# A change to a kernel

A Trainium2 kernel in Tile for eight cores. Each change is traced through the code before it is run; then its result is given, and at the end why.

## The inputs

From the reference program:

~~~python
kernel_name = 'mk_seq_postln_d1_jaxref_r8_49c361'
_drawn_inputs = setup_float32
def setup_float32(seed: int=0):
    np.random.seed(seed)
    _w = jnp.asarray
    def _L0_attn_setup():
        import jax, jax.numpy as jnp
        import numpy as np
        N_HEAD = 16
        N_EMBED = 256
        N_BLOCK = 256
        THETA = 10000.0
        def _rope_cos_sin(n_head, head_dim):
            freqs = THETA ** (-(jnp.arange(0, head_dim, 2, dtype=jnp.float32) / head_dim))
            t = jnp.arange(n_head, dtype=jnp.float32)
            ang = jnp.outer(t, freqs)
            return (jnp.cos(ang)[None, :, None, :], jnp.sin(ang)[None, :, None, :])
        def _apply_rope(x, cos, sin):
            B, H, T, hd = x.shape
            xp = x.reshape(B, H, T, hd // 2, 2)
            a, b = (xp[..., 0], xp[..., 1])
            out = jnp.stack([a * cos - b * sin, a * sin + b * cos], axis=-1)
            return out.reshape(B, H, T, hd)
        key = jax.random.key(0)
        ks = jax.random.split(key, 5)
        E = N_EMBED
        x = jax.random.normal(ks[0], (2, 256, E), dtype=jnp.float32)
        s = 1.0 / np.sqrt(E)
        w_attn = jax.random.normal(ks[1], (E, 3 * E), dtype=jnp.float32) * s
        b_attn = jnp.zeros((3 * E,), dtype=jnp.float32)
        w_proj = jax.random.normal(ks[2], (E, E), dtype=jnp.float32) * s
        b_proj = jnp.zeros((E,), dtype=jnp.float32)
        return {'x': x, 'w_attn': w_attn, 'b_attn': b_attn, 'w_proj': w_proj, 'b_proj': b_proj}
    _L0_attn_in = _L0_attn_setup()
    def _L0_ffn_setup():
        import jax, jax.numpy as jnp
        import numpy as np
        D_MODEL = 256
        FFN = 512
        N_EXPERTS = 8
        TOP_K = 2
        key = jax.random.key(0)
        k1, k2, k3, k4 = jax.random.split(key, 4)
        scale = 0.02
        hidden_states = jax.random.normal(k1, (4, 128, D_MODEL), dtype=jnp.float32)
        router_w = jax.random.normal(k2, (N_EXPERTS, D_MODEL), dtype=jnp.float32) * scale
        ws = jax.random.normal(k3, (N_EXPERTS, 2 * FFN, D_MODEL), dtype=jnp.float32) * scale
        w2s = jax.random.normal(k4, (N_EXPERTS, D_MODEL, FFN), dtype=jnp.float32) * scale
        return {'hidden_states': hidden_states, 'router_w': router_w, 'ws': ws, 'w2s': w2s}
    _L0_ffn_in = _L0_ffn_setup()
    _d = {'L0_attn_x': _L0_attn_in['x'], 'L0_attn_w_attn': _L0_attn_in['w_attn'], 'L0_attn_b_attn': _L0_attn_in['b_attn'], 'L0_attn_w_proj': _L0_attn_in['w_proj'], 'L0_attn_b_proj': _L0_attn_in['b_proj'], 'L0_ffn_router_w': _L0_ffn_in['router_w'], 'L0_ffn_ws': _L0_ffn_in['ws'], 'L0_ffn_w2s': _L0_ffn_in['w2s']}
    _x0 = _d['L0_attn_x']
    _d['L0_attn_x'] = jax.random.normal(jax.random.fold_in(jax.random.key(0), 1), (4, 512, 256), dtype=_x0.dtype)
    del _x0
    return _d
def setup_float32(seed=0):
    import zlib
    import numpy as np
    out = dict(_drawn_inputs(seed))
    spreads = {'L0_attn_b_attn': (0.0, 0.751), 'L0_attn_b_proj': (0.0, 0.1)}
    factors = {'L0_ffn_router_w': 3.812, 'L0_ffn_ws': 3.319, 'L0_ffn_w2s': 3.322}
    for name, (base, spread) in spreads.items():
        noise = np.random.default_rng([zlib.crc32(name.encode()), seed]).standard_normal(out[name].shape)
        drawn = base * np.exp(spread * noise) if base else spread * noise
        out[name] = jnp.asarray(drawn.astype(out[name].dtype))
    for name, factor in factors.items():
        out[name] = (out[name] * factor).astype(out[name].dtype)
    return out
def setup_inputs():
    return {k: jnp.asarray(v).astype(jnp.bfloat16) for k, v in setup_float32(0).items()}
~~~

## The kernel

This version passes the check below.

~~~python
from contextlib import ExitStack
import concourse.bass as bass
from concourse import mybir
BF = mybir.dt.bfloat16
FH = mybir.dt.float16
F32 = mybir.dt.float32
U32 = mybir.dt.uint32
I32 = mybir.dt.int32
ALU = mybir.AluOpType
AX = mybir.AxisListType
ACTF = mybir.ActivationFunctionType
NEG = -1.0e30
EPS = 1e-5
LIM2 = 75.0 * 75.0
H, HD, E, D, T, CAP = 16, 16, 8, 256, 512, 64
def input_shard_spec():
    return {"L0_attn_x": (("core_a", "core_b"), None, None)}
def layernorm(nc, work, dst, src, mhalf):
    stats = work.tile([128, 6], F32, name="stats", tag="stats")
    mv = work.tile([128, 2], F32, name="mv", tag="mv")
    rs = work.tile([128, 1], F32, name="rs", tag="rs")
    nc.vector.bn_stats(stats[:], src)
    nc.vector.bn_aggr(mv[:], stats[:])
    nc.vector.tensor_scalar(rs[:], mv[:, 1:2], EPS, None, op0=ALU.add)
    nc.gpsimd.tensor_tensor(rs[:], rs[:], mhalf[:], op=ALU.pow)
    nc.vector.tensor_scalar(dst, src, mv[:, 0:1], rs[:], op0=ALU.subtract, op1=ALU.mult)
    return rs
class Banks:
    def __init__(self, pool, banks):
        self.pool, self.banks, self.n = pool, banks, 0
    def tile(self, shape, dtype, name, tag=None):
        bank = self.banks[self.n % len(self.banks)]
        self.n += 1
        return self.pool.tile(shape, dtype, name=f"{name}_b{bank}_{self.n}", offset=2048 * bank)
def safe_path(nc, ins, pools, g, res):
    const, work, psS, psM, psO = pools
    x, w_attn, b_attn = ins["L0_attn_x"], ins["L0_attn_w_attn"], ins["L0_attn_b_attn"]
    id_b, ones, brow, wp, rw_sb = g["id_b"], g["ones"], g["brow"], g["wp"], g["rw_sb"]
    wsT, w2T, mhalf, wa = g["wsT"], g["w2T"], g["mhalf"], g["wa"]
    x_sb = const.tile([128, 4, D], BF, name="x_sb")
    h_sp = g["h_sp"]
    for pos, blk in enumerate((h_sp, 1 - h_sp, 3 - h_sp, 2 + h_sp)):
        nc.sync.dma_start(out=x_sb[:, pos, :], in_=x[0, bass.ds(blk * 128, 128), :])
    id_f = const.tile([128, 128], F32, name="id_f")
    nc.gpsimd.tensor_copy(id_f[:], id_b[:])
    rwT = const.tile([128, 2, E], F32, name="rwT_s")
    p = psM.tile([128, 2, E], BF, name="pm", tag="pm")
    for k in range(2):
        nc.tensor.transpose(p[:, k, :], rw_sb[:, k * 128:(k + 1) * 128], id_b[0:E, 0:E])
    nc.vector.tensor_copy(rwT[:], p[:])
    wq_aug = const.tile([128, H, 32], BF, name="wq_aug")
    wk_aug = const.tile([128, H, 32], BF, name="wk_aug")
    nc.vector.memset(wq_aug[:], 0.0)
    nc.vector.memset(wk_aug[:], 0.0)
    ba = b_attn[:].rearrange("(o t h d) -> o t h d", o=1, t=3, h=H)
    nc.sync.dma_start(out=wq_aug[0:1, :, 0:HD], in_=ba[:, 0])
    nc.sync.dma_start(out=wk_aug[0:1, :, 0:HD], in_=ba[:, 1])
    dmask = const.tile([128, 128], BF, name="dmask_s")
    nc.gpsimd.memset(dmask[:], 0.0)
    nc.gpsimd.affine_select(out=dmask[:], in_=dmask[:], pattern=[[-1, 128]], base=0,
                            channel_multiplier=1, compare_op=ALU.is_ge, fill=NEG)
    iota8 = const.tile([128, E], F32, name="iota8")
    nc.gpsimd.iota(iota8[:], pattern=[[1, E]], base=0, channel_multiplier=0,
                   allow_small_or_imprecise_dtypes=True)
    nc.vector.memset(wk_aug[0:1, :, 16:17], 1.0)
    nc.vector.memset(wk_aug[32:33, :, 17:18], 1.0)
    nc.vector.memset(wk_aug[64:65, :, 18:19], 1.0)
    nc.vector.memset(wq_aug[32:33, :, 17:18], 1.0)
    nc.vector.memset(wq_aug[64:65, :, 18:19], 1.0)
    aug_k = const.tile([128, T], BF, name="aug_k")
    aug_q = const.tile([128, 2, 128], BF, name="aug_q")
    nc.vector.memset(aug_k[:], 0.0)
    nc.vector.memset(aug_q[:], 0.0)
    nc.vector.memset(aug_k[0:1, :], 1.0)
    nc.vector.memset(aug_q[0:1, :, :], 1.0)
    nc.vector.memset(aug_q[32:33, 0, :], 1.0)
    nc.vector.memset(aug_q[64:65, 1, :], 1.0)
    flag = const.tile([128, 2, 128], BF, name="flag")
    nc.vector.memset(flag[:], 0.0)
    nc.vector.memset(flag[32:33, 0, :], NEG)
    nc.vector.memset(flag[64:65, 1, :], NEG)
    h_v = g["h_v"]
    flag2 = flag[:].rearrange("p a b -> p (a b)")
    nc.vector.tensor_copy(aug_k[32:33, 128:256], flag2[32:33, bass.ds(h_v * 128, 128)])
    nc.vector.tensor_copy(aug_k[64:65, 384:512], flag2[64:65, bass.ds(h_v * 128, 128)])
    wq = const.tile([128, 2, H, 32], BF, name="wq")
    wk = const.tile([128, 2, H, 32], BF, name="wk")
    nc.vector.memset(wq[:], 0.0)
    nc.vector.memset(wk[:], 0.0)
    for k in range(2):
        nc.vector.tensor_copy(wq[:, k, :, 0:HD], wa[:, k, 0:D].rearrange("p (h d) -> p h d", h=H))
        nc.vector.tensor_copy(wk[:, k, :, 0:HD], wa[:, k, D:2 * D].rearrange("p (h d) -> p h d", h=H))
    xT = const.tile([128, 2, T], BF, name="xT_s")
    for pos in range(4):
        p = psM.tile([128, 2, 128], BF, name="pm", tag="pm")
        for k in range(2):
            nc.tensor.transpose(p[:, k, :], x_sb[:, pos, k * 128:(k + 1) * 128], id_b[:])
        nc.vector.tensor_copy(xT[:, :, pos * 128:(pos + 1) * 128], p[:])
    kT = const.tile([128, 4, T], BF, name="kT_s")
    qT = const.tile([128, 4, 2, 128], BF, name="qT_s")
    xq = xT[:].rearrange("p k (s two t) -> p k s two t", s=2, two=2)
    for c in range(4):
        p = psM.tile([128, T], F32, name="pm", tag="pm")
        for k in range(2):
            nc.tensor.matmul(p[:], wk[:, k, 4 * c:4 * c + 4, :], xT[:, k, :], start=k == 0, stop=False)
        nc.tensor.matmul(p[:], wk_aug[:, 4 * c:4 * c + 4, :], aug_k[:], start=False, stop=True)
        nc.vector.tensor_copy(kT[:, c, :], p[:])
        p = psM.tile([128, 2, 128], F32, name="pm", tag="pm")
        for k in range(2):
            nc.tensor.matmul(p[:], wq[:, k, 4 * c:4 * c + 4, :], xq[:, k, :, 0, :], start=k == 0, stop=False)
        nc.tensor.matmul(p[:], wq_aug[:, 4 * c:4 * c + 4, :], aug_q[:], start=False, stop=True)
        nc.vector.tensor_copy(qT[:, c], p[:])
    v = const.tile([128, 4, H, 17], BF, name="v_s")
    nc.vector.memset(v[:], 16.0)
    for pos in range(4):
        p = psM.tile([128, H, HD], F32, name="pm", tag="pm")
        for k in range(2):
            nc.tensor.matmul(p[:], xT[:, k, pos * 128:(pos + 1) * 128], wa[:, k, 2 * D:3 * D],
                             start=k == 0, stop=False)
        nc.tensor.matmul(p[:], ones[:], brow[:, 2 * D:3 * D], start=False, stop=True)
        nc.vector.tensor_copy(v[:, pos, :, 0:HD], p[:])
    def attention(s):
        n = 2 * (s + 1)
        diag = 2 * s
        negm = work.tile([128, H, 32], BF, name="negm", tag="negm")
        nc.vector.memset(negm[:], 0.0)
        qa = work.tile([128, 4, 128], BF, name="qa", tag="qa")
        o = psO.tile([128, H, 17], F32, name="po", tag="po")
        for c in range(4):
            for half in range(2):
                p = psS.tile([128, 2, 512], F32, name="ps", tag="ps")
                for jj in range(2):
                    r = slice(32 * (2 * half + jj), 32 * (2 * half + jj) + 32)
                    nc.tensor.matmul(p[:, jj, 0:n * 128], qT[r, c, s, :], kT[r, c, 0:n * 128],
                                     start=True, stop=True)
                for jj in range(2):
                    nc.tensor.matmul(p[:, jj, diag * 128:(diag + 1) * 128], id_b[:], dmask[:],
                                     start=False, stop=True, skip_group_check=True)
                hh = 4 * c + 2 * half
                nc.vector.tensor_reduce(negm[:, hh:hh + 2, 16:17], p[:, :, 0:n * 128], axis=AX.X,
                                        op=ALU.max, negate=True)
            p = psM.tile([128, 128], BF, name="pm", tag="pm")
            nc.tensor.transpose(p[:], negm[:, 4 * c:4 * c + 4, :], id_b[:])
            nc.vector.tensor_tensor(qa[:, c, :], p[:], qT[:, c, s, :], op=ALU.add)
        for c in range(4):
            for half in range(2):
                p = psS.tile([128, 2, 512], F32, name="ps", tag="ps")
                for b in range(n):
                    for jj in range(2):
                        r = slice(32 * (2 * half + jj), 32 * (2 * half + jj) + 32)
                        nc.tensor.matmul(p[:, jj, b * 128:(b + 1) * 128], kT[r, c, b * 128:(b + 1) * 128],
                                         qa[r, c, :], start=True, stop=True)
                hh = 4 * c + 2 * half
                pT = work.tile([128, 2, 4, 128], BF, name="pT_s", tag="pT_s")
                nc.scalar.activation(pT[:, :, 0:n, :].rearrange("p h b q -> p h (b q)"), p[:, :, 0:n * 128], ACTF.Exp)
                nc.gpsimd.affine_select(out=pT[:, :, diag, :], in_=pT[:, :, diag, :],
                                        pattern=[[0, 2], [1, 128]], base=0, channel_multiplier=-1,
                                        compare_op=ALU.is_ge, fill=0.0)
                for jj in range(2):
                    for b in range(n):
                        nc.tensor.matmul(o[:, hh + jj, :], pT[:, jj, b, :], v[:, b, hh + jj, :],
                                         start=b == 0, stop=b == n - 1)
        rec = work.tile([128, H, 1], F32, name="rec_s", tag="rec_s")
        nc.vector.reciprocal(rec[:], o[:, :, 16:17])
        on = work.tile([128, H, HD], BF, name="on_s", tag="on_s")
        nc.vector.tensor_tensor(on[:], o[:, :, 0:HD], rec[:].to_broadcast([128, H, HD]), op=ALU.mult)
        oT = work.tile([128, 2, 128], BF, name="oT_s", tag="oT_s")
        p = psM.tile([128, 2, 128], BF, name="pm", tag="pm")
        for k in range(2):
            nc.tensor.transpose(p[:, k, :], on[:, 8 * k:8 * k + 8, :], id_b[:])
        nc.vector.tensor_copy(oT[:], p[:])
        y = psM.tile([128, D], F32, name="pm", tag="pm")
        nc.tensor.matmul(y[:], id_b[:], x_sb[:, 2 * s, :], start=True, stop=False)
        nc.tensor.matmul(y[:], ones[:], brow[:, 3 * D:4 * D], start=False, stop=False)
        for k in range(2):
            nc.tensor.matmul(y[:], oT[:, k, :], wp[:, k, :], start=False, stop=k == 1)
        return y
    x2 = const.tile([128, 2, D], F32, name="x2_s")
    x2T = const.tile([128, 2, 2, 128], BF, name="x2T_s")
    comb = const.tile([128, 2, E], F32, name="comb_s")
    acc = const.tile([128, 2, D], F32, name="acc_s")
    def post(s, y):
        layernorm(nc, work, x2[:, s, :], y[:], mhalf)
        p = psM.tile([128, 2, 128], F32, name="pm", tag="pm")
        for k in range(2):
            nc.tensor.transpose(p[:, k, :], x2[:, s, k * 128:(k + 1) * 128], id_f[:])
        x2f = work.tile([128, 2, 128], F32, name="x2f_s", tag="x2f_s")
        nc.vector.tensor_copy(x2T[:, :, s, :], p[:])
        nc.vector.tensor_copy(x2f[:], p[:])
        lg = psM.tile([128, E], F32, name="pm", tag="pm")
        for k in range(2):
            nc.tensor.matmul(lg[:], x2f[:, k, :], rwT[:, k, :], start=k == 0, stop=k == 1)
        ls = work.tile([128, E], F32, name="ls_s", tag="ls_s")
        nc.vector.tensor_copy(ls[:], lg[:])
        top = work.tile([128, 8], F32, name="top_s", tag="top_s")
        idx = work.tile([128, 8], U32, name="idx_s", tag="idx_s")
        idf = work.tile([128, 2], F32, name="idf_s", tag="idf_s")
        nc.vector.max_with_indices(top[:], idx[:], ls[:])
        nc.vector.tensor_copy(idf[:], idx[:, 0:2])
        dl = work.tile([128, 1], F32, name="dl_s", tag="dl_s")
        w = work.tile([128, 2], F32, name="w_s", tag="w_s")
        nc.vector.tensor_tensor(dl[:], top[:, 0:1], top[:, 1:2], op=ALU.subtract)
        nc.scalar.activation(dl[:], dl[:], ACTF.Tanh, scale=0.5)
        nc.vector.tensor_scalar(w[:, 0:1], dl[:], 0.5, 0.5, op0=ALU.mult, op1=ALU.add)
        nc.vector.tensor_scalar(w[:, 1:2], dl[:], -0.5, 0.5, op0=ALU.mult, op1=ALU.add)
        c2 = work.tile([128, E], F32, name="c2_s", tag="c2_s")
        nc.vector.tensor_scalar(comb[:, s, :], iota8[:], idf[:, 0:1], w[:, 0:1], op0=ALU.is_equal, op1=ALU.mult)
        nc.vector.tensor_scalar(c2[:], iota8[:], idf[:, 1:2], w[:, 1:2], op0=ALU.is_equal, op1=ALU.mult)
        nc.vector.tensor_tensor(comb[:, s, :], comb[:, s, :], c2[:], op=ALU.add)
    def moe(e, s):
        p = psS.tile([128, 2, 4, 128], F32, name="ps", tag="ps")
        for gu in range(2):
            for i in range(4):
                for k in range(2):
                    nc.tensor.matmul(p[:, gu, i, :], wsT(e, k, 4 * gu + i),
                                     x2T[:, k, s, :], start=k == 0, stop=k == 1)
        sg = work.tile([128, 4, 128], BF, name="sg_s", tag="sg_s")
        nc.scalar.activation(sg[:], p[:, 0], ACTF.Silu)
        hT = work.tile([128, 4, 128], BF, name="hT_s", tag="hT_s")
        nc.vector.tensor_tensor(hT[:], p[:, 1], sg[:], op=ALU.mult)
        y = psO.tile([128, D], F32, name="po", tag="po")
        for i in range(4):
            nc.tensor.matmul(y[:], hT[:, i, :], w2T(e, i), start=i == 0, stop=i == 3)
        prev = x2[:, s, :] if e == 0 else acc[:, s, :]
        nc.vector.scalar_tensor_tensor(acc[:, s, :], y[:], comb[:, s, e:e + 1], prev, op0=ALU.mult, op1=ALU.add)
    for s in range(2):
        post(s, attention(s))
    for s in range(2):
        for e in range(E):
            moe(e, s)
    for s in range(2):
        layernorm(nc, work, res[:, s, :], acc[:, s, :], mhalf)
def kernel(tc, ins, outs):
    nc = tc.nc
    x = ins["L0_attn_x"]
    w_attn, b_attn = ins["L0_attn_w_attn"], ins["L0_attn_b_attn"]
    w_proj, b_proj = ins["L0_attn_w_proj"], ins["L0_attn_b_proj"]
    rw, ws, w2s = ins["L0_ffn_router_w"], ins["L0_ffn_ws"], ins["L0_ffn_w2s"]
    out = outs[0]
    with ExitStack() as st:
        const = st.enter_context(tc.sbuf_pool(name="const", bufs=1))
        work = st.enter_context(tc.sbuf_pool(name="work", bufs=2))
        big = st.enter_context(tc.sbuf_pool(name="big", bufs=8))
        psum = st.enter_context(tc.psum_pool(name="psum", bufs=1))
        st.enter_context(tc.manual_schedule())
        def bank(b, shape, dtype, name):
            return psum.tile(shape, dtype, name=name, offset=2048 * b)
        x_nat = const.tile([128, 4, D], BF, name="x_nat")
        nc.sync.dma_start(out=x_nat[:], in_=x[0].rearrange("(n p) d -> p n d", p=128))
        wa = const.tile([128, 2, 3 * D], BF, name="wa")
        wav = w_attn[:, :].rearrange("(k p) f -> p k f", p=128)
        nc.scalar.dma_start(out=wa[:, :, 0:2 * D], in_=wav[:, :, 0:2 * D])
        brow = const.tile([128, 4 * D], BF, name="brow")
        rw_sb = const.tile([E, D], BF, name="rw_sb")
        nc.sync.dma_start(out=rw_sb[:], in_=rw[:, :])
        wp = const.tile([128, 2, D], BF, name="wp")
        nc.sync.dma_start(out=wp[:], in_=w_proj[:, :].rearrange("(k p) f -> p k f", p=128))
        nc.gpsimd.memset(brow[:], 0.0)
        nc.scalar.dma_start(out=wa[:, :, 2 * D:3 * D], in_=wav[:, :, 2 * D:3 * D])
        nc.sync.dma_start(out=brow[0:1, 0:3 * D], in_=b_attn[:].rearrange("(o f) -> o f", o=1))
        nc.sync.dma_start(out=brow[0:1, 3 * D:4 * D], in_=b_proj[:].rearrange("(o f) -> o f", o=1))
        bv = const.tile([128, 1, D], BF, name="bv")
        bp = const.tile([128, 1, D], BF, name="bp")
        nc.scalar.dma_start(out=bv[:, 0], in_=b_attn[2 * D:3 * D].partition_broadcast(128))
        nc.scalar.dma_start(out=bp[:, 0], in_=b_proj[:].partition_broadcast(128))
        wsT_t = [const.tile([128, 2, 2048], BF, name=f"wsT{q}") for q in range(4)]
        w2T_t = [const.tile([128, 4, 512], BF, name=f"w2T{q}") for q in range(4)]
        wpT = const.tile([128, 2, D], BF, name="wpT")
        nc.sync.dma_start_transpose(out=wpT[:], in_=w_proj[:, :])
        for q in range(4):
            nc.sync.dma_start_transpose(out=wsT_t[q][:], in_=ws[2 * q:2 * q + 2].rearrange("e f d -> (e f) d"))
            nc.sync.dma_start_transpose(out=w2T_t[q][:], in_=w2s[2 * q:2 * q + 2].rearrange("e d f -> (e d) f"))
        def wsT(e, k, i):
            return wsT_t[e // 2][:, k, (e % 2) * 1024 + i * 128:(e % 2) * 1024 + (i + 1) * 128]
        def w2T(e, i):
            return w2T_t[e // 2][:, i, (e % 2) * D:(e % 2 + 1) * D]
        warm = const.tile([128, 512], BF, name="warm")
        nc.vector.memset(warm[:], 0.0)
        id_b = const.tile([128, 128], BF, name="id_b")
        nc.vector.memset(id_b[:], 1.0)
        ind = const.tile([128, 8, 16], BF, name="ind")
        nc.vector.memset(ind[:], 1.0)
        ind2 = ind[:].rearrange("p a b -> p (a b)")
        mhalf = const.tile([128, 1], F32, name="mhalf")
        nc.vector.memset(mhalf[:], -0.5)
        h_v = nc.vector.snap(nc.vector.partition_id() % 2)
        ones = const.tile([128, 128], BF, name="ones")
        nc.vector.memset(ones[:], 1.0)
        tri = const.tile([128, 128], BF, name="tri")
        nc.vector.memset(tri[:], 1.0)
        v = const.tile([128, 5, H, 17], FH, name="v")
        nc.vector.memset(v[:, 0:4, :, 16:17], 16.0)
        nc.vector.memset(v[:, 4], 0.0)
        lim = const.tile([1, 11], F32, name="lim")
        nc.vector.memset(lim[:, 0:8], float(CAP) + 0.5)
        nc.vector.memset(lim[:, 8:10], 0.5)
        nc.vector.memset(lim[:, 10:11], 256.5)
        tiny = const.tile([128, 1], F32, name="tiny")
        nc.scalar.activation(tiny[:], mhalf[:], ACTF.Exp)
        nc.gpsimd.affine_select(out=id_b[:], in_=id_b[:], pattern=[[-1, 128]], base=0,
                                channel_multiplier=1, compare_op=ALU.is_equal, fill=0.0)
        par_i = const.tile([128, 1], I32, name="par_i")
        nc.gpsimd.iota(par_i[:], pattern=[[0, 1]], base=0, channel_multiplier=1)
        nc.gpsimd.affine_select(out=ind[:], in_=ind[:], pattern=[[-16, 8], [0, 16]], base=0,
                                channel_multiplier=1, compare_op=ALU.is_ge, fill=0.0)
        nc.gpsimd.affine_select(out=ind[:], in_=ind[:], pattern=[[16, 8], [0, 16]], base=15,
                                channel_multiplier=-1, compare_op=ALU.is_ge, fill=0.0)
        id_h = const.tile([128, 128], FH, name="id_h")
        nc.gpsimd.tensor_copy(id_h[:], id_b[:])
        nc.gpsimd.affine_select(out=tri[:], in_=tri[:], pattern=[[1, 128]], base=-1,
                                channel_multiplier=-1, compare_op=ALU.is_ge, fill=0.0)
        iom = const.tile([128, CAP], BF, name="iom")
        nc.gpsimd.iota(iom[:], pattern=[[1, CAP]], base=-128, channel_multiplier=0,
                       allow_small_or_imprecise_dtypes=True)
        wpx = const.tile([128, 2, D + E], FH, name="wpx")
        nc.gpsimd.tensor_copy(wpx[:, :, 0:D], wp[:])
        h_g = nc.gpsimd.snap(nc.gpsimd.partition_id() % 2)
        d0 = bank(0, [128, 512], F32, "d0")
        for i in range(7):
            nc.tensor.matmul(d0[:], warm[:, 0:128], warm[:], start=True, stop=True)
        meo = const.tile([128, 2], F32, name="meo")
        nc.vector.tensor_scalar(par_i[:], par_i[:], 16, None, op0=ALU.bitwise_and)
        nc.vector.tensor_scalar(meo[:, 0:1], par_i[:], 8, None, op0=ALU.is_lt)
        nc.vector.tensor_scalar(meo[:, 1:2], par_i[:], 8, None, op0=ALU.is_gt)
        xT = const.tile([128, 2, T], BF, name="xT")
        px = [bank(6 + i, [128, 2, 2, 128], BF, f"px{i}") for i in range(2)]
        for n in range(4):
            for k in range(2):
                nc.tensor.transpose(px[n // 2][:, n % 2, k, :], x_nat[:, n, k * 128:(k + 1) * 128], id_b[:])
        for pos, blk in enumerate((h_v, 1 - h_v, 1 - h_v, h_v)):
            src = px[pos // 2][:, bass.ds(blk, 1)].rearrange("p o k t -> p (o k) t")
            nc.vector.tensor_copy(xT[:, :, pos * 128:(pos + 1) * 128], src)
        rst = const.tile([E, 6], F32, name="rst")
        rmv = const.tile([E, 2], F32, name="rmv")
        rwc = const.tile([E, 2, D], FH, name="rwc")
        rwf = const.tile([E, D], F32, name="rwf")
        xb = const.tile([128, 2, D], FH, name="xb")
        bl = const.tile([E, 1], F32, name="bl")
        blf = const.tile([E, E], F32, name="blf")
        bld = const.tile([E, 2, E], FH, name="bld")
        def r0():
            nc.vector.bn_stats(rst[:], rw_sb[:])
            nc.vector.bn_aggr(rmv[:], rst[:])
            prod = const.tile([E, D], F32, name="prod")
            nc.vector.scalar_tensor_tensor(prod[:], rw_sb[:], rmv[:, 0:1], bp[0:E, 0, :], op0=ALU.subtract,
                                           op1=ALU.mult, accum_out=bl[:])
            nc.gpsimd.tensor_scalar(rwf[:], rw_sb[:], rmv[:, 0:1], None, op0=ALU.subtract)
            nc.gpsimd.tensor_copy(rwc[:, 0, :], rwf[:])
            nc.gpsimd.tensor_tensor(rwc[:, 1, :], rwf[:], rwc[:, 0, :], op=ALU.subtract)
            nc.gpsimd.tensor_scalar(blf[:], id_b[0:E, 0:E], bl[:], None, op0=ALU.mult)
            nc.gpsimd.tensor_copy(bld[:, 0, :], blf[:])
            nc.gpsimd.tensor_tensor(bld[:, 1, :], blf[:], bld[:, 0, :], op=ALU.subtract)
            for s, blk in enumerate((h_g, 3 - h_g)):
                nc.gpsimd.tensor_tensor(xb[:, s:s + 1, :], x_nat[:, bass.ds(blk, 1), :], bp[:], op=ALU.add)
        mx = [const.tile([128, 10], BF, name=f"mx{s}") for s in range(2)]
        qz = const.tile([128, 2, 2, 2, 128], FH, name="qz")
        kT = const.tile([128, 2, T], FH, name="kT")
        sqk = const.tile([128, 2, T], BF, name="sqk")
        km2 = const.tile([128, 2], F32, name="km2")
        qm2 = const.tile([128, 2, 2], F32, name="qm2")
        pq = [bank(0, [128, 2, 128], F32, "pq0"), bank(4, [128, 2, 128], F32, "pq1")]
        pqn = [bank(1, [128, 2, 128], F32, "pqn0"), bank(5, [128, 2, 128], F32, "pqn1")]
        pk = [bank(6, [128, T], F32, "pk0"), bank(7, [128, T], F32, "pk1")]
        pkn = [bank(2, [128, T], F32, "pkn0"), bank(3, [128, T], F32, "pkn1")]
        sqq = [const.tile([128, 2, 128], BF, name=f"sqq{s}") for s in range(2)]
        sc = const.tile([128, 1], F32, name="sc")
        ok = const.tile([128, 2], F32, name="ok")
        def q_proj(s):
            for c in range(2):
                for k in range(2):
                    nc.tensor.matmul(pq[s][:, c, :], wa[:, k, 128 * c:128 * (c + 1)],
                                     xT[:, k, 256 * s:256 * s + 128], start=k == 0, stop=False)
                nc.tensor.matmul(pq[s][:, c, :], brow[:, 128 * c:128 * (c + 1)], ones[:], start=False, stop=True)
        def k_proj(c):
            for k in range(2):
                nc.tensor.matmul(pk[c][:], wa[:, k, D + 128 * c:D + 128 * (c + 1)], xT[:, k, :],
                                 start=k == 0, stop=k == 1)
        def v_proj(pv, half):
            for i in range(2):
                pos = 2 * half + i
                for k in range(2):
                    nc.tensor.matmul(pv[:, i], xT[:, k, pos * 128:(pos + 1) * 128], wa[:, k, 2 * D:3 * D],
                                     start=k == 0, stop=k == 1)
        def v_out(pv, half):
            nc.vector.tensor_tensor(v[:, 2 * half:2 * half + 2, :, 0:HD], pv[:],
                                    bv[:].rearrange("p o (h d) -> p o h d", h=H).to_broadcast([128, 2, H, HD]),
                                    op=ALU.add)
        rounds = []
        begun = [False, False]
        def qk(r_no):
            t, kap, qap, dests, diag, s = rounds[r_no]
            p = bank(2 * (r_no % 2), [128, 2, 2, 2, 128], F32, f"ps{r_no}")
            for c in range(2):
                for jj in range(2):
                    r = slice(32 * (2 * t + jj), 32 * (2 * t + jj) + 32)
                    nc.tensor.matmul(p[:, jj, c], kap(r, c), qap(r, c), start=True, stop=True)
            return p
        def ex(r_no, p):
            pT = big.tile([128, 2, 2, 2, 128], BF, name="pT", tag="pT")
            nc.scalar.activation(pT[:], p[:], ACTF.Exp, scale=sc[:] if rounds[r_no][5] else 1.0)
            if rounds[r_no][4]:
                pf = pT[:].rearrange("p a b e q -> p (a b e) q")
                nc.gpsimd.affine_select(out=pf, in_=pf, pattern=[[0, 8], [1, 128]], base=0,
                                        channel_multiplier=-1, compare_op=ALU.is_ge, fill=0.0)
            return pT
        def pv_acc(r_no, pT):
            t, kap, qap, dests, diag, _ = rounds[r_no]
            for c in range(2):
                for jj in range(2):
                    for e in range(2):
                        hh = 8 * c + 4 * t + 2 * jj + e
                        for s, vap in dests:
                            nc.tensor.matmul(o[s][:, hh, :], pT[:, jj, c, e, :], vap(hh),
                                             start=not begun[s], stop=True, skip_group_check=True)
                            begun[s] = True
        def q_of(s):
            return lambda r, c: qz[r, s, c]
        def k_of(pos):
            return lambda r, c: kT[r, c, pos * 128:(pos + 1) * 128]
        kvar = const.tile([128, 2, 128], FH, name="kvar")
        qvar = const.tile([128, 1, 512], FH, name="qvar")
        qvar4 = qvar[:].rearrange("p o (c e t) -> p (o c) e t", c=2, e=2)
        vvar = const.tile([128, 2, H * 17], FH, name="vvar")
        vvar4 = vvar[:].rearrange("p s (h d) -> p s h d", h=H)
        def v_var(s):
            return lambda hh: vvar4[:, s, hh, :]
        def v_of(pos):
            return lambda hh: v[:, pos, hh, :]
        var = [(t, lambda r, c: kvar[r, c], lambda r, c: qvar4[r, c], [(0, v_var(0)), (1, v_var(1))], False, False) for t in range(2)]
        dgB = [(t, k_of(2), q_of(1), [(1, v_of(2))], True, False) for t in range(2)]
        for t in range(2):
            rounds.append((t, k_of(0), q_of(0), [(0, v_of(0))], True, True))
        rounds += var + dgB
        for t in range(2):
            for pos in (0, 1):
                rounds.append((t, k_of(pos), q_of(1), [(1, v_of(pos))], False, False))
        o = [None, None]
        def fill(n):
            for _ in range(n):
                nc.tensor.matmul(o[1][:], warm[:, 0:128], warm[:, 0:H * 17], start=not begun[1], stop=True,
                                 skip_group_check=True)
                begun[1] = True
        def q_sq(s):
            nc.scalar.activation(sqq[s][:], pq[s][:], ACTF.Square)
        def q_max(s):
            nc.vector.tensor_reduce(qm2[:, s], pqn[s][:], axis=AX.X, op=ALU.max)
        r0()
        q_proj(0)
        q_sq(0)
        k_proj(0)
        nc.scalar.activation(sqk[:, 0, :], pk[0][:], ACTF.Square)
        k_proj(1)
        nc.scalar.activation(sqk[:, 1, :], pk[1][:], ACTF.Square)
        nc.tensor.matmul(pqn[0][:], ind2, sqq[0][:], start=True, stop=True)
        q_max(0)
        q_proj(1)
        q_sq(1)
        for c in range(2):
            nc.tensor.matmul(pkn[c][:], ind2, sqk[:, c, :], start=True, stop=True)
            nc.vector.tensor_reduce(km2[:, c:c + 1], pkn[c][:], axis=AX.X, op=ALU.max)
        for e in range(2):
            nc.scalar.activation(qz[:, 0, :, e, :], pq[0][:], ACTF.Copy, scale=meo[:, e:e + 1])
        for ts in (slice(0, 128), slice(128, T)):
            for c in range(2):
                nc.scalar.copy(kT[:, c, ts], pk[c][:, ts])
        rwcT = const.tile([128, 2, 2, E], FH, name="rwcT")
        nc.tensor.matmul(pqn[1][:], ind2, sqq[1][:], start=True, stop=True)
        ps = {0: qk(0)}
        for c in range(2):
            nc.vector.tensor_scalar(mx[0][:, 8 + c:9 + c], km2[:, c:c + 1], qm2[:, 0, c:c + 1], LIM2,
                                    op0=ALU.mult, op1=ALU.is_gt)
        cnt = bank(2, [128, 1], F32, "cnt")
        for c in range(2):
            nc.tensor.matmul(cnt[:], ones[:], mx[0][:, 8 + c:9 + c], start=c == 0, stop=c == 1)
        p = bank(6, [128, 2, 2, E], FH, "prw")
        for g in range(2):
            for k in range(2):
                nc.tensor.transpose(p[:, g, k, :], rwc[:, g, k * 128:(k + 1) * 128], id_h[0:E, 0:E])
        q_max(1)
        nc.vector.tensor_scalar(sc[:], cnt[:], 0.5, None, op0=ALU.is_lt)
        for c in range(2):
            nc.vector.tensor_scalar(ok[:, c:c + 1], km2[:, c:c + 1], qm2[:, 1, c:c + 1], LIM2,
                                    op0=ALU.mult, op1=ALU.is_le)
        nc.gpsimd.tensor_scalar(mx[1][:, 8:10], ok[:], -1.0, 1.0, op0=ALU.mult, op1=ALU.add)
        for c in range(2):
            nc.vector.scalar_tensor_tensor(qz[:, 1, c], pq[1][:, c, :].unsqueeze(1).to_broadcast([128, 2, 128]),
                                           ok[:, c:c + 1], meo[:].unsqueeze(2).to_broadcast([128, 2, 128]),
                                           op0=ALU.mult, op1=ALU.mult)
        ps[1] = qk(1)
        nc.vector.tensor_copy(qvar[:], qz[:].rearrange("p s c e t -> p s (c e t)")[:, bass.ds(1 - h_v, 1), :])
        nc.vector.tensor_copy(kvar[:], kT[:, :, bass.ds((3 - 2 * h_v) * 128, 128)])
        o[1] = bank(7, [128, H, 17], F32, "o1")
        fill(2)
        pv0 = bank(5, [128, 2, H, HD], F32, "pv0")
        v_proj(pv0, 0)
        pv1 = bank(4, [128, 2, H, HD], F32, "pv1")
        v_proj(pv1, 1)
        nc.vector.tensor_copy(rwcT[:], p[:])
        o[0] = bank(6, [128, H, 17], F32, "o0")
        v_out(pv0, 0)
        v_out(pv1, 1)
        vf = v[:].rearrange("p n h d -> p n (h d)")
        nc.vector.tensor_copy(vvar[:, 0:1, :], vf[:, bass.ds(4 - 3 * h_v, 1), :])
        nc.vector.tensor_copy(vvar[:, 1:2, :], vf[:, bass.ds(3 + h_v, 1), :])
        x2h = [const.tile([128, D], FH, name=f"x2h{s}") for s in range(2)]
        frow = const.tile([1, 2, 11], F32, name="frow")
        xg = [const.tile([128, 2, E, CAP], FH, name=f"xg{s}") for s in range(2)]
        wT = [const.tile([128, 4, 128], FH, name=f"wT{s}") for s in range(2)]
        sel = [const.tile([128, E, CAP], BF, name=f"sel{s}") for s in range(2)]
        sw = [const.tile([128, E, CAP], FH, name=f"sw{s}") for s in range(2)]
        on = [const.tile([128, H, HD], FH, name=f"on{s}") for s in range(2)]
        top = [const.tile([128, 8], F32, name=f"top{s}") for s in range(2)]
        rs = [const.tile([128, 1], F32, name=f"rs{s}") for s in range(2)]
        dl = [const.tile([128, 1], F32, name=f"dl{s}") for s in range(2)]
        m1 = [const.tile([128, E], F32, name=f"m1{s}") for s in range(2)]
        mv = [const.tile([128, 2], F32, name=f"mv{s}") for s in range(2)]
        y, oT = [None, None], [None, None]
        def r1(b):
            p = bank(b, [128, 2, E], F32, "pwx")
            for k in range(2):
                for g in range(2):
                    for j in range(2):
                        nc.tensor.matmul(p[:, k, :], wpT[:, j, k * 128:(k + 1) * 128], rwcT[:, g, j, :],
                                         start=g + j == 0, stop=g + j == 2)
            nc.vector.tensor_copy(wpx[:, :, D:D + E], p[:])
        def y_pre(s, b):
            y[s] = bank(b, [128, D + E], F32, f"y{s}")
            nc.tensor.matmul(y[s][:, 0:D], id_h[:], xb[:, s, :], start=True, stop=True)
            for g in range(2):
                for k in range(2):
                    nc.tensor.matmul(y[s][:, D:D + E], xT[:, k, 256 * s:256 * s + 128], rwcT[:, g, k, :],
                                     start=False, stop=True, skip_group_check=True)
                nc.tensor.matmul(y[s][:, D:D + E], ones[0:E, :], bld[:, g, :], start=False, stop=True,
                                 skip_group_check=True)
        def c1_norm(s):
            rec = work.tile([128, H, 1], F32, name="rec", tag="rec")
            nc.vector.reciprocal(rec[:], o[s][:, :, 16:17])
            nc.vector.tensor_tensor(on[s][:], o[s][:, :, 0:HD], rec[:].to_broadcast([128, H, HD]), op=ALU.mult)
        def c2_transpose(s, b):
            p = bank(b, [128, 2, 128], FH, f"po{s}")
            for k in range(2):
                nc.tensor.transpose(p[:, k, :], on[s][:, 8 * k:8 * k + 8, :], id_h[:])
            oT[s] = work.tile([128, 2, 128], FH, name="oT", tag="oT")
            nc.vector.tensor_copy(oT[s][:], p[:])
        def c3_proj(s):
            for k in range(2):
                nc.tensor.matmul(y[s][:], oT[s][:, k, :], wpx[:, k, :], start=False, stop=True, skip_group_check=True)
            lg = y[s][:, D:D + E]
            stats = work.tile([128, 6], F32, name="stats", tag="stats")
            nc.vector.bn_stats(stats[:], y[s][:, 0:D])
            nc.vector.max(top[s][:], lg)
            nc.vector.bn_aggr(mv[s][:], stats[:])
            nc.vector.tensor_scalar(mx[s][:, 0:8], lg, top[s][:, 1:2], None, op0=ALU.is_ge)
            nc.vector.tensor_scalar(rs[s][:], mv[s][:, 1:2], EPS, None, op0=ALU.add)
            nc.gpsimd.tensor_tensor(rs[s][:], rs[s][:], mhalf[:], op=ALU.pow)
        def c4_select(s, b):
            rk = bank(b, [128, E], F32, f"rk{s}")
            nc.tensor.matmul(rk[:], tri[:], mx[s][:, 0:8], start=True, stop=True)
            pos = work.tile([128, E], F32, name="pos", tag="pos")
            nc.vector.scalar_tensor_tensor(pos[:], mx[s][:, 0:8], -128.0, rk[:], op0=ALU.mult, op1=ALU.add)
            def half(hf, eng):
                es = slice(4 * hf, 4 * hf + 4)
                eng.tensor_tensor(sel[s][:, es], pos[:, es].unsqueeze(2).to_broadcast([128, 4, CAP]),
                                  iom[:].unsqueeze(1).to_broadcast([128, 4, CAP]), op=ALU.is_equal)
            half(0, nc.vector)
            if s == 0:
                nc.vector.tensor_scalar(x2h[s][:], y[s][:, 0:D], mv[s][:, 0:1], rs[s][:], op0=ALU.subtract,
                                        op1=ALU.mult)
                half(1, nc.vector)
            else:
                for e in range(4, E):
                    nc.gpsimd.tensor_scalar(sel[s][:, e], iom[:], pos[:, e:e + 1], None, op0=ALU.is_equal)
                nmr = work.tile([128, 1], F32, name="nmr", tag="nmr")
                nc.vector.scalar_tensor_tensor(nmr[:], mv[s][:, 0:1], -1.0, rs[s][:], op0=ALU.mult, op1=ALU.mult)
                nc.scalar.activation(x2h[s][:], y[s][:, 0:D], ACTF.Identity, bias=nmr[:], scale=rs[s][:])
            c4_top(s)
        def c4_top(s):
            nc.vector.tensor_scalar(m1[s][:], y[s][:, D:D + E], top[s][:, 0:1], None, op0=ALU.is_ge)
            nc.vector.scalar_tensor_tensor(dl[s][:], top[s][:, 0:1], top[s][:, 1:2], rs[s][:],
                                           op0=ALU.subtract, op1=ALU.mult)
        pgs = {}
        def c5_gather(s, hf, b):
            es = slice(4 * hf, 4 * hf + 4)
            pg = bank(b, [128, 2, 4, CAP], F32, f"pg{s}{hf}")
            for k in range(2):
                nc.tensor.matmul(pg[:, k], x2h[s][:, k * 128:(k + 1) * 128], sel[s][:, es], start=True, stop=True)
            pgs[s, hf] = pg
        def c5_copy(s, hf):
            es = slice(4 * hf, 4 * hf + 4)
            if hf == 0:
                for i in (0, 2):
                    nc.vector.tensor_copy(xg[s][:, :, i:i + 2], pgs[s, hf][:, :, i:i + 2])
            else:
                nc.scalar.copy(xg[s][:, :, es], pgs[s, hf][:])
        ths = [const.tile([128, 1], F32, name=f"th{s}") for s in range(2)]
        def c6_tanh(s):
            nc.scalar.activation(ths[s][:], dl[s][:], ACTF.Tanh, scale=0.5)
        def c6_weights(s):
            th = ths[s]
            wl = work.tile([128, 1], F32, name="wl", tag="wl")
            nc.vector.tensor_scalar(wl[:], th[:], -0.5, 0.5, op0=ALU.mult, op1=ALU.add)
            cw1 = work.tile([128, E], F32, name="cw1", tag="cw1")
            nc.vector.tensor_scalar(cw1[:], m1[s][:], th[:], None, op0=ALU.mult)
            cw = work.tile([128, E], FH, name="cw", tag="cw")
            nc.vector.scalar_tensor_tensor(cw[:], mx[s][:, 0:8], wl[:], cw1[:], op0=ALU.mult, op1=ALU.add)
            nc.gpsimd.tensor_tensor(sw[s][:], sel[s][:], cw[:].unsqueeze(2).to_broadcast([128, E, CAP]), op=ALU.mult)
        def c7_flag(b):
            cn = bank(b, [1, 2, 10], F32, "cn")
            for s in range(2):
                nc.tensor.matmul(cn[:, s], ones[:, 0:1], mx[s][:], start=True, stop=True)
            nc.vector.tensor_copy(frow[:, :, 0:10], cn[:])
            nc.vector.tensor_reduce(frow[:, :, 10:11], cn[:, :, 0:8], axis=AX.X, op=ALU.add)
        def c8_weights(s, b):
            p = bank(b, [128, 4, 128], FH, f"pw{s}")
            for q in range(4):
                nc.tensor.transpose(p[:, q, :], sw[s][:, 2 * q:2 * q + 2, :], id_h[:])
            nc.scalar.copy(wT[s][:], p[:])
        hTs, pes = {}, {}
        def gu(s, e, b):
            p = bank(b, [128, 2, 4, CAP], F32, f"pe{s}{e}")
            for g in range(2):
                for i in range(4):
                    for k in range(2):
                        nc.tensor.matmul(p[:, g, i, :], wsT(e, k, 4 * g + i), xg[s][:, k, e, :],
                                         start=k == 0, stop=k == 1)
            pes[s, e] = p
        sgs = {}
        def si(s, e):
            sg = work.tile([128, 4, CAP], BF, name="sg", tag="sg", bufs=6)
            nc.scalar.activation(sg[:], pes[s, e][:, 0], ACTF.Silu)
            sgs[s, e] = sg
        def hm(s, e):
            hT = work.tile([128, 4, CAP], BF, name="hT", tag="hT", bufs=8)
            nc.vector.tensor_tensor(hT[:], pes[s, e][:, 1], sgs[s, e][:], op=ALU.mult)
            hTs[s, e] = hT
        def expert(s, e, b):
            gu(s, e, b)
            si(s, e)
            hm(s, e)
        yss, yes = {}, {}
        def w2(s, q, b):
            ye = bank(b, [128, D], F32, f"ye{s}{q}")
            for i in range(4):
                for e in range(2):
                    nc.tensor.matmul(ye[64 * e:64 * e + 64, :], hTs[s, 2 * q + e][:, i, :], w2T(2 * q + e, i),
                                     start=i == 0, stop=i == 3)
            yes[s, q] = ye
        def ysc(s, q, copy=nc.scalar.copy):
            ys = work.tile([128, D], BF, name="ys", tag="ys", bufs=3)
            copy(ys[:], yes[s, q][:])
            yss[s, q] = ys
        def combine(s, q, acc):
            nc.tensor.matmul(acc[:], wT[s][:, q, :], yss[s, q][:], start=False, stop=True, skip_group_check=True)
        fin = [const.tile([128, D], BF, name=f"fin{s}") for s in range(2)]
        allo = [const.tile([128, 8, D], BF, name=f"allo{s}") for s in range(2)]
        lst = [const.tile([128, 6], F32, name=f"lst{s}") for s in range(2)]
        lmv = [const.tile([128, 2], F32, name=f"lmv{s}") for s in range(2)]
        lrs = [const.tile([128, 1], F32, name=f"lrs{s}") for s in range(2)]
        eps = const.tile([128, 1], F32, name="eps")
        nc.vector.memset(eps[:], EPS)
        def ln2_stats(s, acc):
            nc.vector.bn_stats(lst[s][:], acc[:])
            nc.vector.bn_aggr(lmv[s][:], lst[s][:])
            if s == 0:
                nc.vector.tensor_scalar(lrs[s][:], lmv[s][:, 1:2], EPS, None, op0=ALU.add)
                nc.gpsimd.tensor_tensor(lrs[s][:], lrs[s][:], mhalf[:], op=ALU.pow)
            else:
                nc.scalar.activation(lrs[s][:], lmv[s][:, 1:2], ACTF.Abs_reciprocal_sqrt, bias=eps[:])
        def ln2_apply(s, acc):
            nc.vector.tensor_scalar(fin[s][:], acc[:], lmv[s][:, 0:1], lrs[s][:], op0=ALU.subtract, op1=ALU.mult)
        pTs = {}
        def EX(r):
            pTs[r] = ex(r, ps[r])
        def QK(r):
            ps[r] = qk(r)
        def PV(r):
            pv_acc(r, pTs[r])
        EX(0)
        QK(2)
        EX(1)
        QK(3)
        PV(0)
        r1(4)
        y_pre(0, 5)
        EX(2)
        QK(4)
        PV(1)
        PV(2)
        EX(3)
        QK(5)
        PV(3)
        c1_norm(0)
        EX(4)
        QK(6)
        EX(5)
        QK(7)
        c2_transpose(0, 4)
        EX(6)
        QK(8)
        c3_proj(0)
        PV(4)
        EX(7)
        QK(9)
        PV(5)
        c4_select(0, 4)
        PV(6)
        EX(8)
        EX(9)
        y_pre(1, 6)
        fill(2)
        PV(7)
        PV(8)
        c5_gather(0, 0, 4)
        c5_copy(0, 0)
        PV(9)
        c5_gather(0, 1, 0)
        c6_tanh(0)
        nc.scalar.activation(tiny[:], mhalf[:], ACTF.Silu)
        c5_copy(0, 1)
        c1_norm(1)
        gu(0, 0, 1)
        si(0, 0)
        c2_transpose(1, 7)
        gu(0, 1, 2)
        si(0, 1)
        c6_weights(0)
        hm(0, 0)
        c3_proj(1)
        gu(0, 2, 0)
        si(0, 2)
        hm(0, 1)
        gu(0, 3, 1)
        si(0, 3)
        hm(0, 2)
        c4_select(1, 7)
        gu(0, 4, 2)
        si(0, 4)
        c6_tanh(1)
        hm(0, 3)
        w2(0, 0, 3)
        ysc(0, 0)
        c5_gather(1, 0, 7)
        c5_copy(1, 0)
        c5_gather(1, 1, 5)
        c5_copy(1, 1)
        w2(0, 1, 6)
        ysc(0, 1)
        gu(0, 5, 0)
        si(0, 5)
        hm(0, 4)
        c8_weights(0, 3)
        accA = bank(4, [128, D], F32, "accA")
        nc.tensor.matmul(accA[:], id_h[:], x2h[0][:], start=True, stop=True)
        gu(1, 0, 1)
        si(1, 0)
        hm(0, 5)
        c6_weights(1)
        combine(0, 0, accA)
        combine(0, 1, accA)
        gu(1, 1, 2)
        si(1, 1)
        hm(1, 0)
        gu(1, 2, 0)
        si(1, 2)
        hm(1, 1)
        w2(0, 2, 3)
        ysc(0, 2)
        w2(1, 0, 6)
        ysc(1, 0)
        gu(1, 3, 1)
        si(1, 3)
        hm(1, 2)
        gu(0, 6, 2)
        si(0, 6)
        hm(1, 3)
        accB = bank(5, [128, D], F32, "accB")
        nc.tensor.matmul(accB[:], id_h[:], x2h[1][:], start=True, stop=True)
        combine(0, 2, accA)
        c8_weights(1, 7)
        gu(0, 7, 0)
        si(0, 7)
        hm(0, 6)
        c7_flag(3)
        over = const.tile([1, 2, 11], F32, name="over")
        nc.vector.tensor_tensor(over[:], frow[:], lim[:].unsqueeze(1).to_broadcast([1, 2, 11]), op=ALU.is_gt)
        bad = const.tile([1, 1], I32, name="bad")
        nc.vector.tensor_reduce(bad[:], over[:], axis=AX.XY, op=ALU.max)
        gu(1, 4, 1)
        si(1, 4)
        hm(0, 7)
        combine(1, 0, accB)
        gu(1, 5, 2)
        si(1, 5)
        hm(1, 4)
        w2(1, 1, 3)
        ysc(1, 1)
        w2(0, 3, 6)
        ysc(0, 3)
        gu(1, 6, 0)
        si(1, 6)
        hm(1, 5)
        combine(1, 1, accB)
        combine(0, 3, accA)
        col = ExitStack()
        cc = col.enter_context(tc.collective(replica_groups=[list(range(8))], shared_outs=[a[:] for a in allo], sems=2))
        ln2_stats(0, accA)
        gu(1, 7, 1)
        si(1, 7)
        hm(1, 6)
        hm(1, 7)
        nc.scalar.activation(tiny[:], mhalf[:], ACTF.Abs_reciprocal_sqrt)
        w2(1, 2, 3)
        ysc(1, 2)
        ln2_apply(0, accA)
        w2(1, 3, 7)
        ysc(1, 3, nc.vector.tensor_copy)
        combine(1, 2, accB)
        combine(1, 3, accB)
        ln2_stats(1, accB)
        ln2_apply(1, accB)
        flag = nc.values_load(bad[0:1, 0:1], min_val=0, max_val=1)
        h_sp = nc.sync.snap(nc.sync.partition_id() % 2)
        with tc.If(flag > 0, preferred_fallthrough_block=False):
            res = const.tile([128, 2, D], FH, name="res")
            g = dict(id_b=id_b, ones=ones, brow=brow, wp=wp, rw_sb=rw_sb, wsT=wsT, w2T=w2T, mhalf=mhalf, wa=wa,
                     h_sp=h_sp, h_v=h_v)
            pools = (const, work, Banks(psum, (0, 2)), Banks(psum, (6, 7)), Banks(psum, (4,)))
            safe_path(nc, ins, pools, g, res)
            for s in range(2):
                nc.gpsimd.tensor_copy(fin[s][:], res[:, s, :])
        for s in range(2):
            cc.remote_dma_broadcast_einops(allo[s][:], fin[s][:], remote_sem=cc.sems[s], repeat="R p f -> S p R f")
        for s in range(2):
            cc.wait_inc(cc.sems[s], 16, acquire=[allo[s][:]])
        col.close()
        ov = out[:, :, :].rearrange("b (k p) f -> k p b f", p=128)
        for s in range(2):
            av = allo[s][:].rearrange("p (b h) f -> h p b f", h=2)
            for hh in range(2):
                blk = hh if s == 0 else 3 - hh
                (nc.sync if s == 0 or hh == 0 else nc.scalar).dma_start(out=ov[blk], in_=av[hh])
~~~

## The check

Each version is built for the chip and then run in the instruction-level simulator with its race detector on. The run must end, and the outputs must be finite and agree with the reference within bounds. A version can fail by a data race, a semaphore race, a deadlock, NaN or inf, wrong values, a read of memory that it has not written, or a refusal by the build. The simulator fills memory that was never written with NaN and refuses most reads of bytes that still belong to an earlier tile. Tile gives a tile its slot at its first write; tiles of one tag take their slots in the order in which the code first writes them, while other ready work may be reordered; a deadlock over slots is found when the kernel is built. The race detector takes semaphore waits and drains, with what follows from them, as order. Queue order serves between TensorE's matmuls and transposes, except in the row-tile case below; on another engine it does not order a compute instruction's write after an earlier compute instruction's read, whatever the distance. It also counts as data races, when nothing orders them, two engines on one PSUM bank and 32-partition quadrant, reads included; two matmuls from different row tiles of one tiling mode into one bank and quadrant; and two Pool instructions in which different Q7 cores both read or both write the same 16 partitions, the cores being counted from each operand's start partition. A wait on an engine's compute instruction covers its earlier compute instructions. Most reads of SBUF or PSUM bytes last written under another tensor's name are refused, padding included.

## Change 1, to the kernel above

~~~diff
--- before.py
+++ after.py
@@ -1,6 +1,7 @@
 from contextlib import ExitStack
 import concourse.bass as bass
 from concourse import mybir
+from concourse.replica_groups import PhysicalAddress, get_dma_mask_from_physical, logical_to_physical_core_id
 BF = mybir.dt.bfloat16
 FH = mybir.dt.float16
 F32 = mybir.dt.float32
@@ -828,10 +829,18 @@
             safe_path(nc, ins, pools, g, res)
             for s in range(2):
                 nc.gpsimd.tensor_copy(fin[s][:], res[:, s, :])
-        for s in range(2):
-            cc.remote_dma_broadcast_einops(allo[s][:], fin[s][:], remote_sem=cc.sems[s], repeat="R p f -> S p R f")
-        for s in range(2):
-            cc.wait_inc(cc.sems[s], 16, acquire=[allo[s][:]])
+        for arm in tc.SwitchCoreId([mybir.EngineType.Pool], n=128):
+            root = arm.logical - arm.logical % 8
+            to = logical_to_physical_core_id(root)
+            dst = PhysicalAddress.from_phys(to, node_id=0)
+            for s in range(2):
+                cc.remote_dma(allo[s][:, arm.logical % 8], fin[s][:], remote_sem=cc.sems[s], pid=dst.pnc,
+                              routing_id=dst.rid, dma_engine_mask=get_dma_mask_from_physical(int(arm), to))
+            if arm.logical == root:
+                inc = sum(get_dma_mask_from_physical(logical_to_physical_core_id(root + r), to).bit_count()
+                          for r in range(8))
+                for s in range(2):
+                    cc.wait_inc(cc.sems[s], inc, acquire=[allo[s][:]])
         col.close()
         ov = out[:, :, :].rearrange("b (k p) f -> k p b f", p=128)
         for s in range(2):
~~~

### Trace

1. The diff, hunk by hunk.
 - Hunk 1 adds an import of `PhysicalAddress`, `get_dma_mask_from_physical` and `logical_to_physical_core_id`. No memory is touched.
 - Hunk 2 removes two `remote_dma_broadcast_einops` calls and two unconditional `cc.wait_inc(cc.sems[s], 16, acquire=[allo[s][:]])`.
 - Hunk 2 adds a `SwitchCoreId` on Pool with 128 arms. Each arm sends `fin[s]` to `allo[s][:, arm.logical % 8]` of core `root`. Only the arm with `arm.logical == root` waits.
 - Touched: `allo[0]`, `allo[1]` (each [128, 8, 256] BF), `fin[0]`, `fin[1]` (each [128, 256] BF) and `cc.sems[0..1]`. No PSUM bank or pool tag is touched, and no tile is added.

2. Shapes of the new send. The destination is `allo[s][:, arm.logical % 8]`, that is [128, 256] BF after the integer index. The source `fin[s][:]` is [128, 256] BF. Both rows are 512 bytes and the dtypes match, so no cast arises. Memory is SBUF on both sides, which a DMA can reach. The shape question closes on `fin = [const.tile([128, D], BF, ...`.

3. The arms by hand.
 - Core 0: `root = 0`, slot 0, destination core 0.
 - Core 3: `root = 3 - 3 = 0`, slot 3, destination core 0.
 - Core 7: `root = 7 - 7 = 0`, slot 7, destination core 0.
 - An arm such as 13 has root 8 and slot 5, but it is not taken within the group `list(range(8))` if the cores run as logical 0..7.
 So the slots 0..7 of core 0's `allo[s]` are each written once, by different cores. No two senders overlap.

4. Does slot r hold what the output expects on core 0? The output uses `allo[s][:].rearrange("p (b h) f -> h p b f", h=2)`, with slot = 2b + h. The old repeat `"R p f -> S p R f"` put sender rank r at position r of the middle dimension. The new index `arm.logical % 8` is the same rank. `h_v = partition_id() % 2` is the h of that slot. The values on core 0 therefore keep their places.

5. Semaphore on core 0. For each s, eight senders each use the mask `get_dma_mask_from_physical(int(arm), to)`. The wait sums `bit_count()` of the mask over `logical_to_physical_core_id(root + r)` for r in 0..7. Suspicion: does the sender's mask use the same first argument as the receiver's sum? The sender passes `int(arm)`, the receiver passes a physical id. With `arm.logical` as a separate attribute, `int(arm)` reads as the physical id, so the two agree. The body that maps a mask to increments is left out. The Trainium skill (DMA: Bandwidth & Descriptors) states that each participating engine's last descriptor is a strongly ordered +1 landing after that engine's data, which is the count that the sum assumes. The old constant of 16 fits eight senders at two each. Nothing printed makes the wait unreachable.

6. Could the wait on s = 0 be met by s = 1's increments? `sems=2` gives one semaphore for each s, and the sends name `cc.sems[s]`. The two counts are separate and each wait is for the full sum. This closes on `remote_sem=cc.sems[s]`.

7. Is `fin` complete before the sends? Vector writes it in `ln2_apply`, and Pool rewrites it under `tc.If(flag > 0)`. The sends name `fin[s][:]` as source, which is a tracked access, and the switch comes after the If in the code. No later line rewrites `fin`. This place closes.

8. Cores 1..7, the removed part. Before, every core received a broadcast from all eight, and every core ran the wait with `acquire=[allo[s][:]]`. After, the destination is always `to = logical_to_physical_core_id(root)`, which is core 0. Question: who writes `allo[s]` in core 3's own SBUF?
 - `allo = [const.tile([128, 8, D], BF, ...)]` is only an allocation.
 - No memset of `allo` exists. `eps`, `lim`, `warm` and the others have theirs.
 - `safe_path` writes `res`, which goes to `fin`, never `allo`.
 - Core 3's `remote_dma(allo[s][:, 3], ...)` names core 0 as its `pid`, so the bytes land in core 0's SBUF.
 Therefore all 8 slots of `allo[0]` and `allo[1]` on core 3, and likewise on cores 1, 2 and 4..7, stay unwritten.

9. Do those cores read `allo`? The lines after `col.close()` are outside the switch and unconditional: `av = allo[s][:].rearrange(...)`, then for s = 0, hh = 0 `blk` 0; s = 0, hh = 1 `blk` 1; s = 1, hh = 0 `blk` 3; s = 1, hh = 1 `blk` 2. All four DMAs run on every core and together cover every row of that core's `out`. On cores 1..7 they copy bytes that nothing has written. The simulator fills such bytes with NaN, so `out` there is NaN throughout. No wait could mend this, because no write comes at all.

10. Could only core 0's `out` be looked at? The kernel prints only `input_shard_spec`, naming `L0_attn_x`. No output sharding is printed, and the parent built the whole `out` on all eight cores. The code that picks outputs is not among the printed lines. The deliberate `if arm.logical == root` around the wait fits a design in which only core 0's copy counts. That leaves a real chance of a pass, but the check states finite outputs and forbids reading memory never written, and the copies run on all cores.

11. Engine legality. The switch lists only `EngineType.Pool`, and its body holds remote DMAs and waits, which the parent also issued outside any switch. `acquire=[allo[s][:]]` inside the root's arm must order the Sync and Scalar output DMAs on core 0 after Pool's wait. They read `allo`, which the block names, so a dependency on the block exists. How the builder merges 128 arms is not printed, and no fault follows from the printed lines.

12. Weighing. Core 0's gather closes on slot numbers, the separate semaphores and the summed increment. On seven cores the four output DMAs read an `allo` with no writer, on every schedule. A refusal of the read itself is the nearest alternative, but a plain DMA copy of NaN-filled bytes would show first as NaN in those cores' `out`. The forecast is NaN in the outputs of the non-root cores. A pass remains possible only if core 0's copy alone is inspected.

Verdict before the run: it produces NaN or inf (chance of passing: 32 in 100).

### Result

The version read memory that it had not written, or went out of bounds.

~~~text
concourse.bass_interp.WorkerFailure: Worker process crashed during simulation: 2 (exit code 1), 3 (exit code 1), 5 (exit code 1), 6 (exit code 1), 7 (exit code 1), 8 (exit code 1)
Worker 2 raised RuntimeError: Attempt to read data for sbuf tensor allo0_358 (id: 88) accessed memory that's uninitialized
(The other workers' errors are in this exception's `raised`, and on stderr.)
~~~

## Why change 1 failed

Another version passed the same check. Against the failing version:

~~~diff
--- before.py
+++ after.py
@@ -704,6 +704,8 @@
         QK(9)
         PV(5)
         c4_select(0, 4)
+        for a in allo:
+            nc.gpsimd.memset(a[:], 0.0)
         PV(6)
         EX(8)
         EX(9)
~~~

The change sends every `fin[s]` to `root` alone: `to = logical_to_physical_core_id(root)`, with `root` 0 for logical cores 0 to 7. Before it, the broadcast filled all eight slots of every core's `allo[s]`. Now cores 1 to 7 have no writer for `allo`, which is only allocated by `const.tile`. The final DMAs, `dma_start(out=ov[blk], in_=av[hh])`, still run on every core.

The wait does not stop them. Here, by default, `cc.wait_inc` announces a count that later reads of the acquired buffer await, and at the join the other arms are padded up to the largest count. A non-root core's read therefore proceeds, and the simulator refuses it: "sbuf tensor allo0_358 ... uninitialized", from worker 2. Six of eight workers crashed; the errors of the other five are not printed. The tensor is `allo[0]`, from its name.

The deciding rule, no read of bytes never written, comes from the check and the message.

Hunk 1 adds `nc.gpsimd.memset(a[:], 0.0)` for both tiles. It silences the check: cores 1 to 7 then write zeros to `out`, not the result, while core 0 is filled by the sends. A chip would likely copy stale SBUF bytes on those cores and run on (not run); the passing zeros suggest their `out` is not compared.

The trace in hindsight. The cause was right, but the predicted form was not: a refused read came, not NaN in an output. Steps 8 and 9 decided it: no line writes `allo` on cores 1 to 7, and the four output DMAs read it.

Step 9 is false in "`out` there is NaN throughout", and step 12 in "would show first as NaN": the read itself is refused, so no NaN reaches an output. Step 1 is false in "Only the arm with `arm.logical == root` waits", step 8 in "every core ran the wait", and step 11 in "after Pool's wait": by default `wait_inc` executes nothing, and the later reads wait for the count.

Step 10's doubt is settled largely: zeros on seven cores pass, so their values are likely not compared, yet the read is still checked on them. Step 5 rested on the unprinted mask code; the passing version bears its sum out in the simulator.

To carry over. When a broadcast to all cores becomes a gather to one, list the reads of the receive buffer that still run on every core, and check that each core has a writer for those bytes.
